# A change to a kernel

A Trainium2 kernel in raw Bass. Each change is traced through the code before it is run; then its result is given, and at the end why.

## The inputs

From the reference program:

~~~python
kernel_name = 'mk_sandwich_d2_jaxref_r8_4eff46'
~~~

The reference program's inputs, by name, type and shape:

~~~text
L0_attn_x: float32 [2, 512, 512]
L0_attn_codes_attn: int32 [4, 512, 512]
L0_attn_scales_attn: float32 [4, 512, 8]
L0_attn_codes_gu: int32 [2, 1792, 512]
L0_attn_scales_gu: float32 [2, 1792, 8]
L0_attn_codes_down: int32 [512, 1792]
L0_attn_scales_down: float32 [512, 28]
L0_attn_lora_A_h: float32 [6, 16, 512]
L0_attn_lora_A_down: float32 [16, 1792]
L0_attn_lora_B_attn: float32 [4, 512, 16]
L0_attn_lora_B_gu: float32 [2, 1792, 16]
L0_attn_lora_B_down: float32 [512, 16]
L0_ffn_W_base: float32 [512, 512]
L0_ffn_b_base: float32 [512]
L0_ffn_W_router: float32 [8, 512]
L0_ffn_b_router: float32 [8]
L0_ffn_lora_A: float32 [8, 512, 16]
L0_ffn_lora_B: float32 [8, 16, 512]
L1_attn_Wqkv: float32 [512, 544]
L1_attn_Wo: float32 [512, 512]
L1_ffn_W_gate: float32 [512, 8]
L1_ffn_b_gate: float32 [8]
L1_ffn_W_e: float32 [8, 512, 512]
L1_ffn_b_e: float32 [8, 512]
~~~

## The kernel

This version passes the check below. Parts that the changes do not touch are left out, as marked.

~~~python
from contextlib import ExitStack
import concourse.bass as bass
from concourse import mybir
F32 = mybir.dt.float32
F16 = mybir.dt.float16
BF16 = mybir.dt.bfloat16
I32 = mybir.dt.int32
U32 = mybir.dt.uint32
ALU = mybir.AluOpType
ACT = mybir.ActivationFunctionType
AX_X = mybir.AxisListType.X
P = 128
T = 1024
TT = T // P
D = 512
KC = D // P
HF = T // 512
INTER = 1792
OC = INTER // P
HEADS, HD = 32, 16
NE = 8
R = 16
WSCALE = 256.0
EPS = 1e-5
NEG = -1e30
# ... lines 26 to 29 left out
LA = {"qk": 0, "v": 512, "o": 1024, "gu": 1536, "down": 2048}
LA_N = 2048 + INTER
LB = {"qk": 0, "v": 512, "o": 1024, "gu": 1536, "down": 1536 + 2 * INTER}
LB_N = 2048 + 2 * INTER
N_ATTN, N_GU, N_DOWN = 8, 14, 7
N_HU = N_ATTN + N_GU + N_DOWN
def nf4_line(i, j):
    s = (NF4[j] - NF4[i]) / (j - i)
    return s, NF4[i] - s * i
POS = [nf4_line(8, 9), nf4_line(10, 11), nf4_line(12, 13), nf4_line(14, 15)]
MINUS = [tuple(-a for a in nf4_line(i, i + 1)) for i in (6, 4, 2, 0)]
class Ring:
    def __init__(self, sem, name, slots, keys):
        self.slots = slots
        self.n = len(slots)
        self.index = {k: i for i, k in enumerate(keys)}
        assert len(self.index) == len(keys)
        self.full_sems = [sem(f"{name}_full{s}") for s in range(self.n)]
        self.free_sems = [sem(f"{name}_free{s}") for s in range(self.n)]
    def at(self, key):
        return self.slots[self.index[key] % self.n]
    def full(self, key):
        return self.full_sems[self.index[key] % self.n]
    def free(self, key):
        return self.free_sems[self.index[key] % self.n]
    def wait_free(self, eng, key):
        use = self.index[key] // self.n
        if use:
            eng.wait_ge(self.free(key), use)
    def wait_full(self, eng, key):
        eng.wait_ge(self.full(key), self.index[key] // self.n + 1)
    def wait_read(self, eng, key):
        eng.wait_ge(self.free(key), self.index[key] // self.n + 1)
    def wait_all_free(self, eng):
        total = len(self.index)
        for s in range(self.n):
            uses = (total - s + self.n - 1) // self.n
            if uses:
                eng.wait_ge(self.free_sems[s], uses)
def sandwich(nc, I, out):
    ctx = ExitStack()
    with ctx:
        sems = {}
        def S(name):
            if name not in sems:
                sems[name] = ctx.enter_context(nc.semaphore(name))
            return sems[name]
        ARENA = 207 * 1024
        arena = ctx.enter_context(nc.sbuf_tensor("arena", [P, ARENA // 4], F32))
        K = 1024
        def at(offset, cols, dt=F32):
            size = cols * {F32: 4, I32: 4, U32: 4, F16: 2, BF16: 2}[dt]
            assert offset % 4 == 0 and size % 4 == 0 and offset + size <= ARENA, (offset, size)
            v = arena[:, offset // 4:(offset + size) // 4]
            return v if dt == F32 else v.bitcast(dt)
        def grid(offset, a, b, dt=F32):
            return at(offset, a * b, dt).rearrange("p (a b) -> p a b", a=a)
        X = grid(0, TT, D)
        M16 = [grid(0, KC, T, F16), grid(8 * K, KC, T, F16)]
        SG = grid(0, 4, 512)
        HFULL = grid(8 * K, 4, 512)
        XT = [grid(16 * K, KC, T, F16), grid(24 * K, KC, T, F16)]
        GUW = [[grid(o * K, KC, 512, F16) for o in halves_at]
               for halves_at in ((96, 100), (88, 92), (64, 68), (16, 20), (24, 28), (72, 100), (16, 20))]
        X1T = [grid(32 * K, KC, T, F16), grid(40 * K, KC, T, F16)]
        XN_A = grid(32 * K, 4, D)
        H16 = [grid(48 * K, OC, T, F16), grid(76 * K, OC, T, F16)]
        MW = [grid(48 * K, KC, D, F16), grid(52 * K, KC, D, F16)]
        OW = [grid(56 * K, KC, D, F16), grid(60 * K, KC, D, F16)]
        L32 = at(64 * K, LA_N + LB_N)
        DW = [grid(104 * K, OC, D, F16), grid(118 * K, OC, D, F16)]
        MSUM = grid(104 * K, KC, D)
        PB = grid(132 * K, 4, 1024)
        NB = grid(148 * K, 2, 1024)
        LN_ = grid(156 * K, 3, 1024)
        CODES = grid(168 * K, 2, 1024, I32)
        SC = grid(176 * K, 2, 1024)
        L16 = at(184 * K, LA_N + LB_N, F16)
        STAGE = [at(132 * K, 2048), at(140 * K, 2048)]
        PT4 = at(132 * K, 4096).rearrange("p (s h t) -> p s h t", s=2, h=4)
        XN_C = grid(132 * K, 2, D)
        YN_B = grid(136 * K, 2, D)
        XN_B = grid(148 * K, 2, D)
        YN = grid(152 * K, 2, D)
        OT = grid(148 * K, 2, D)
        STAGE_E = [at(156 * K, 2048), at(164 * K, 2048)]
        o = 156 * K
        BW = [grid(o, KC, D, F16), grid(o + 4 * K, KC, D, F16)]
        o += 8 * K
        QW = [grid(o, KC, D, F16), grid(o + 4 * K, KC, D, F16)]
        o += 8 * K
        WOW = [grid(o, KC, D, F16), grid(o + 4 * K, KC, D, F16)]
        o += 8 * K
        BE = at(o, NE * D, F16)
        o += 8 * K
        RN = NE + NE * R
        RW = [grid(o, KC, RN, F16), grid(o + KC * RN * 2, KC, RN, F16)]
        o += KC * RN * 4
        LBW = [at(o, D, F16), at(o + K, D, F16)]
        o += 2 * K
        BB = at(o, D, F16)
        o += K
        KW = [grid(o, KC, P, F16), grid(o + K, KC, P, F16)]
        o += 2 * K
        VW = [grid(o, KC, HD, F16), grid(o + KC * HD * 2, KC, HD, F16)]
        o += KC * HD * 4
        GW = [grid(o, KC, NE, F16), grid(o + KC * NE * 2, KC, NE, F16)]
        o += KC * NE * 4
        assert o <= 199 * K
        HWF = grid(o, 2, P)
        o += K
        RSB = grid(o + K, 2, RN)
        HWT = grid(o, 2, 2 * P, F16)
# ... lines 143 to 145 left out
        IDF = at(o, P)
# ... lines 147 to 149 left out
        ONES = at(o, P, F16)
        o += 2 * P
        IDB = at(o, P, BF16)
        o += 2 * P
        MASKQ = at(o, P, BF16)
        o += 2 * P
        MASKK = at(o, P, BF16)
        o += 2 * P
        SMALL = at(o, (ARENA - o) // 4)
        so = [0]
        def small(a, b=1):
            v = SMALL[:, so[0]:so[0] + a * b].rearrange("p (a b) -> p a b", a=a)
            so[0] += a * b
            return v
        norms = [(s, w) for s in "ABCD" for w in "xy"]
        slots = {k: 4 if k == ("A", "x") else 2 for k in norms}
        STAT = {k: small(slots[k], 6) for k in norms}
        MV = {k: small(slots[k], 2) for k in norms}
        SD = {k: small(slots[k], 1) for k in norms}
        RS = {k: small(slots[k], 1) for k in norms}
        NM = {k: small(slots[k], 1) for k in norms}
        EPSX = small(1, 1)[:, 0, :]
        EPSY = small(1, 1)[:, 0, :]
        RB = small(1, NE)[:, 0, :]
        GB = small(1, NE)[:, 0, :]
        INVK = small(1, NE)[:, 0, :]
        CUM = small(3, 4 + NE)
        ZB = small(6, NE)
        GS = small(TT, NE)
        LT = small(NE, NE)
        CMP = small(2, NE * NE)
        QX = [grid(32 * K + 32 * K * b, HEADS, 512, F16) for b in range(HF)]
        ATTN = grid(96 * K, TT, D)
        Q16 = [grid(112 * K, KC, T, F16), grid(120 * K, KC, T, F16)]
        K16 = [at(128 * K, T, F16), at(130 * K, T, F16)]
        KX = at(201 * K, T, F16)
        V1 = grid(152 * K, TT, 32)
        MX = grid(153 * K, TT, HEADS)
        MROW = at(154 * K, T, F16)
        RDEN = grid(128 * K, 2, 16)
        EW = [[grid((o + 4 * h) * K, KC, D, F16) for h in range(2)] for o in (112, 120, 32, 40, 48, 56, 64, 72)]
        YACC = grid(80 * K, 2, D)
        YE = grid(84 * K, 2, D)
        YZ = grid(88 * K, 2, D)
        psum = ctx.enter_context(nc.psum_tensor("psum", [P, 8, 512], F32))
        def banks(first, count, each=1):
            return [psum[:, i, :] if each == 1 else psum[:, i:i + each, :] for i in range(first, first + count * each, each)]
        j_hf = [(j, hf) for j in range(KC) for hf in range(HF)]
# ... lines 198 to 204 left out
        ring_b = Ring(S, "mix", banks(2, 4), range(TT))
        STEPS_B = TT + 6
        small_tiles = []
        for s in range(STEPS_B):
            small_tiles += [("TC", s - 6)] if 0 <= s - 6 < TT else []
            small_tiles += [("TB", s - 2), ("r", s - 2)] if 0 <= s - 2 < TT else []
            small_tiles += [("H", s - 3)] if 0 <= s - 3 < TT else []
        ring_s = Ring(S, "small", banks(6, 2), small_tiles)
        proj = [[("k", b)] + [("v", 4 * b + i) for i in range(4)] + [("q", j, b) for j in range(KC)] for b in range(HF)]
        ring_p = Ring(S, "proj", banks(0, 2), proj[0] + proj[1])
        proj_split = [key for p in proj for key in p if key[0] != "v"]
        proj_at = {TT + 2: proj[0][:5], TT + 3: proj[0][5:7], TT + 4: proj[0][7:]}
        max_tiles = []
        for tt in range(TT):
            max_tiles += [(tt, h) for h in range(HEADS)] + [(tt, "t")]
        ring_max = Ring(S, "max", banks(0, 2), max_tiles)
        score_tiles = [(b, hg, j, hp) for b in range(HF) for hg in range(8) for j in range(4) for hp in range(2)]
        ring_sc = Ring(S, "score", banks(2, 2, 2), score_tiles)
        groups = [(b, hg) for b in range(HF) for hg in range(8)]
        ring_pv = Ring(S, "pv", banks(6, 2), [k for g in groups for k in (("pv", *g), ("pt", *g))])
        STEPS_D = TT + 3
# ... lines 226 to 239 left out
        NW = len(pieces) - NE
        N_FIRST = 4
        def stage(i):
            if i >= NW:
                q = i - NW
                return STAGE_E[q % 2], S(f"stage_e{q % 2}"), q // 2 + 1, i - 2 if q >= 2 else None
            if i >= N_FIRST:
                return STAGE[1], S("stage1"), N_FIRST // 2 + i - N_FIRST + 1, i - 1
            return STAGE[i % 2], S(f"stage{i % 2}"), i // 2 + 1, i - 2 if i >= 2 else None
# ... lines 249 to 266 left out
        STEPS_A = N_HU + 2
        assert max(taken_at) < STEPS_A
        def two_tiles(i):
            return range(2 * i, 2 * i + 2) if 0 <= i < TT // 2 else ()
        def flat(v):
            return v.rearrange("p a b -> p (a b)") if len(v.shape) == 3 else v
        def cols(n):
            return n // 2, n % 2
        def hu_weight(n, half):
            if n < N_ATTN:
                m, kh = cols(n)
                return (OW if m == 3 else MW)[half][:, 2 * kh:2 * kh + 2, :]
            if n < N_ATTN + N_GU:
                c, kh = cols(n - N_ATTN)
                return GUW[c][half][:, 2 * kh:2 * kh + 2, :]
            j = 2 * (n - N_ATTN - N_GU)
            return DW[half][:, j:j + 2, :]
        def n_scale_dmas(n):
            return sum(2 if i >= N_ATTN + N_GU else 1 for i in range(n % 2, n + 1, 2))
        q_dram = [nc.dram_tensor(f"q_half{i}", (D, T), F16, kind="Internal").ap() for i in range(2)]
        k_dram = [nc.dram_tensor(f"k_half{i}", (HD, T), F16, kind="Internal").ap() for i in range(2)]
        m_dram = nc.dram_tensor("minus_max", (HEADS, T), F16, kind="Internal").ap()
# ... lines 289 to 338 left out
            def load_piece(i):
                name, src, n, _ = pieces[i]
                slot, loaded, _, previous = stage(i)
                if previous is None:
                    if i < NW:
                        sp.wait_ge(S("w_low"), N_HU - 4)
                else:
                    sp.wait_ge(S("piece"), previous + 1)
                sp.dma_start(slot[:, 0:n], src).then_inc(loaded, 16)
# ... lines 348 to 390 left out
            def scaled(n):
                pool.wait_ge(S("table"), n + 1)
                pool.wait_ge(S(f"scales{n % 2}"), 16 * n_scale_dmas(n))
                v = PB[:, n % 4, :].rearrange("p (k o) -> p k o", k=2)
                dst = MSUM[:, 2 * n:2 * n + 2, :] if n < 2 else v
                sc = SC[:, n % 2, :]
                s = sc.rearrange("p (k o) -> p k o", k=2) if n >= N_ATTN + N_GU else \
                    sc[:, 0:512].rearrange("p (a o) -> p a o", a=1).to_broadcast([P, 2, 512])
                nc.gpsimd.tensor_tensor(dst, v, s, ALU.mult).then_inc(S("scaled"), 1)
            def low(n):
                pool.wait_ge(S("w_high"), n - 3)
                nc.gpsimd.tensor_tensor(hu_weight(n, 1), PB[:, n % 4, :].rearrange("p (k o) -> p k o", k=2),
                                        hu_weight(n, 0), ALU.subtract).then_inc(S("w_low"), 1)
            n_low = [0]
            def lora_low(c_first, c_last):
                (a0, b0), (a1, b1) = c_first, c_last
                for p0, n_p, c0, c1 in ((32, 32, a0, a1), (96, 32, a0, a1), (64, 64, LA_N + b0, LA_N + b1)):
                    v16, v32 = L16[p0:p0 + n_p, c0:c1], L32[p0:p0 + n_p, c0:c1]
                    nc.gpsimd.tensor_tensor(v16, v32, v16, ALU.subtract).then_inc(S("lora_low"), 1)
                    n_low[0] += 1
                    pool.wait_ge(S("lora_low"), n_low[0])
# ... lines 412 to 444 left out
        def _(act):
            def ln_out(s, tt, src, eps, out_tile, sig):
                act.wait_ge(S(s + "y_stat"), 4 * tt + 2)
                nc.scalar.activation(SD[s, "y"][:, tt % 2, :], MV[s, "y"][:, tt % 2, 1:2], ACT.Sqrt, bias=eps).then_inc(S(s + "y_sd"), 1)
                act.wait_ge(S(s + "y_stat"), 4 * tt + 4)
                if tt >= 2:
                    act.wait_ge(S(s + "x_new"), tt - 1)
                nc.scalar.activation(out_tile, src, ACT.Identity, bias=NM[s, "y"][:, tt % 2, :],
                                     scale=RS[s, "y"][:, tt % 2, :]).then_inc(sig, 1)
            def ln_in_sd(s, tt):
                act.wait_ge(S(s + "x_stat"), 4 * tt + 2)
                nc.scalar.activation(SD[s, "x"][:, tt % 2, :], MV[s, "x"][:, tt % 2, 1:2], ACT.Sqrt, bias=EPS).then_inc(S(s + "x_sd"), 1)
            def ln_in(s, tt, xn, ring, key):
                act.wait_ge(S(s + "x_stat"), 4 * tt + 4)
                if tt >= 2:
                    ring.wait_full(act, key(tt - 2))
                nc.scalar.activation(xn[:, tt % 2, :], X[:, tt, :], ACT.Identity, bias=NM[s, "x"][:, tt % 2, :],
                                     scale=RS[s, "x"][:, tt % 2, :]).then_inc(S(s + "xn"), 1)
            def high(dst, src, scale, sig):
                nc.scalar.activation(dst, src, ACT.Copy, scale=scale).then_inc(sig, 1)
            def t_high(s, tt, ring, key):
                ring.wait_full(act, key)
                high(XT[0][:, :, P * tt:P * tt + P], ring.at(key).rearrange("p (k t) -> p k t", k=KC), 1.0, S(s + "t_high"))
# ... lines 468 to 537 left out
            def piece_high(i):
                name, src, n, dst = pieces[i]
                slot, loaded, count, _ = stage(i)
                act.wait_ge(loaded, 16 * count)
                d = flat(dst[0]) if isinstance(dst, list) else dst
                high(d, slot[:, 0:n], WSCALE, S("piece_high"))
            for i in range(N_FIRST):
                piece_high(i)
            def take_projection(key):
                ring_p.wait_full(act, key)
                if key[0] == "v":
                    if key[1] == 0:
                        act.wait_ge(S("v1_ones"), 2)
                    nc.scalar.activation(V1[:, key[1], 0:HD], ring_p.at(key)[:, 0:HD], ACT.Copy,
                                         scale=1 / WSCALE).then_inc(ring_p.free(key), 1)
                elif key[0] == "k":
                    high(K16[0][:, 512 * key[1]:512 * key[1] + 512], ring_p.at(key), HD ** -0.5 / WSCALE, S("proj_high"))
                else:
                    high(Q16[0][:, key[1], 512 * key[2]:512 * key[2] + 512], ring_p.at(key), 1 / WSCALE, S("proj_high"))
            for s in range(STEPS_B):
                if 0 <= s - 4 < TT:
                    t = s - 4
                    ring_s.wait_full(act, ("H", t))
                    high(HWT[:, t % 2, 0:P], ring_s.at(("H", t))[:, 0:P], 1.0, S("hw_high"))
                if 0 <= s - 6 < TT:
# ... lines 563 to 572 left out
                if 0 <= t < TT:
                    ring_b.wait_full(act, t)
                    ln_out("B", t, ring_b.at(t), EPS * WSCALE ** 2, YN_B[:, t % 2, :], ring_b.free(t))
                    ln_in_sd("C", t)
                    ln_in("C", t, XN_C, ring_s, lambda i: ("TC", i))
                if 0 <= s - 2 < TT:
                    t = s - 2
                    ring_s.wait_full(act, ("r", t))
                    if t >= 2:
                        act.wait_ge(S("hw"), t - 1)
                    nc.scalar.activation(RSB[:, t % 2, :], ring_s.at(("r", t))[:, 0:RN], ACT.Copy,
                                         scale=1 / WSCALE).then_inc(ring_s.free(("r", t)), 1)
                if 2 <= s < 2 + NW - N_FIRST:
                    piece_high(N_FIRST + s - 2)
                for key in proj_at.get(s, []):
                    take_projection(key)
            for key in proj[1]:
                take_projection(key)
            def minus_max(tt):
                ring_max.wait_full(act, (tt, "t"))
                nc.scalar.activation(MROW[0:HEADS, P * tt:P * tt + P], ring_max.at((tt, "t"))[0:HEADS, 0:P],
                                     ACT.Copy, scale=-1.0).then_inc(ring_max.free((tt, "t")), 1)
            def probs(b, hg, j):
                i = (b * 8 + hg) * 4 + j
                w = 512 - P * j
                if i >= 2:
                    pb, phg, pj = (i - 2) // 32, (i - 2) // 4 % 8, (i - 2) % 4
                    if pj == 3:
                        ring_pv.wait_full(act, ("pv", pb, phg))
                    else:
                        act.wait_ge(S("pv_done"), 3 * (pb * 8 + phg) + pj + 1)
                for hp in range(2):
                    ring_sc.wait_full(act, (b, hg, j, hp))
                    nc.scalar.activation(PT4[:, i % 2, 2 * hp:2 * hp + 2, 0:w], ring_sc.at((b, hg, j, hp))[:, :, 0:w],
                                         ACT.Exp).then_inc(ring_sc.free((b, hg, j, hp)), 1)
            for tt in range(4):
                minus_max(tt)
            for b in range(HF):
                for hg in range(8):
                    for j in range(4):
                        probs(b, hg, j)
                    if b == 1 and hg < NE - 2:
                        if hg == 0:
                            act.wait_ge(S("qk_out0"), 16 * (2 + 2 * KC))
                            act.wait_ge(S("qk_out1"), 16 * (2 + 2 * KC))
                        if hg == 2:
                            ring_sc.wait_full(act, (0, 7, 3, 1))
                        piece_high(NW + hg)
                    if b == 0 and hg % 2 == 1:
                        minus_max(4 + hg // 2)
            def a_high(tt):
                ring_tail.wait_full(act, ("aT", tt))
                high(XT[0][:, :, P * tt:P * tt + P], ring_tail.at(("aT", tt)).rearrange("p (k t) -> p k t", k=KC), 1.0, S("a_high"))
            def last_ln(tt):
                act.wait_ge(S("Dy_stat"), 4 * tt + 2)
                nc.scalar.activation(SD["D", "y"][:, tt % 2, :], MV["D", "y"][:, tt % 2, 1:2], ACT.Sqrt, bias=EPS).then_inc(S("Dy_sd"), 1)
                act.wait_ge(S("Dy_stat"), 4 * tt + 4)
                if tt >= 2:
                    act.wait_ge(S("Dx_new"), tt - 1)
                nc.scalar.activation(YZ[:, tt % 2, :], YACC[:, tt % 2, :], ACT.Identity, bias=NM["D", "y"][:, tt % 2, :],
                                     scale=RS["D", "y"][:, tt % 2, :]).then_inc(S("Dyn"), 1)
            for s in range(STEPS_D):
                if s < TT:
                    a_high(s)
                if s < 2:
                    if s == 0:
                        ring_sc.wait_full(act, (1, 7, 3, 1))
                    piece_high(NW + NE - 2 + s)
                if 0 <= s - 2 < TT:
                    t_high("D", s - 2, ring_tail, ("TD", s - 2))
                t = s - 1
# ... lines 644 to 649 left out
                for e in range(NE if t >= 0 else 0):
# ... lines 651 to 658 left out
                    nc.scalar.activation(YE[:, i % 2, :] if e else YACC[:, t % 2, :], ring_tail.at(("e", e, t)),
                                         ACT.Relu, scale=GS[:, t, e:e + 1]).then_inc(ring_tail.free(("e", e, t)), 1)
                    if e == 2 and t:
                        last_ln(t - 1)
            last_ln(TT - 1)
        @block.vector
        def _(dve):
            V = nc.vector
            def stats(s, w, tt, src):
                i = tt % 2
                done = S(s + w + "_stat")
                V.bn_stats(STAT[s, w][:, i, :], src).then_inc(done, 1)
                dve.wait_ge(done, 4 * tt + 1)
                V.bn_aggr(MV[s, w][:, i, :], STAT[s, w][:, i, :]).then_inc(done, 1)
                dve.wait_ge(S(s + w + "_sd"), tt + 1)
                V.reciprocal(RS[s, w][:, i, :], SD[s, w][:, i, :]).then_inc(done, 1)
                dve.wait_ge(done, 4 * tt + 3)
                V.scalar_tensor_tensor(out=NM[s, w][:, i, :], in0=MV[s, w][:, i, 0:1], scalar=-1.0, in1=RS[s, w][:, i, :],
                                       op0=ALU.mult, op1=ALU.mult).then_inc(done, 1)
            def add_residual(s, tt, yn):
                V.tensor_tensor(X[:, tt, :], X[:, tt, :], yn[:, tt % 2, :], ALU.add).then_inc(S(s + "x_new"), 1)
                dve.wait_ge(S(s + "x_new"), tt + 1)
            def low(dst, src, scale, hi, sig):
                V.scalar_tensor_tensor(out=dst, in0=src, scalar=scale, in1=hi, op0=ALU.mult,
                                       op1=ALU.subtract).then_inc(sig, 1)
            def t_low(s, tt, ring, key):
                cols_ = slice(P * tt, P * tt + P)
                dve.wait_ge(S(s + "t_high"), tt + 1)
                low(XT[1][:, :, cols_], ring.at(key).rearrange("p (k t) -> p k t", k=KC), 1.0,
                    XT[0][:, :, cols_], ring.free(key))
            V.memset(L32[:, LA_N:LA_N + LB_N], 0.0).then_inc(S("lora_zero_b"), 1)
            V.memset(CUM, 0.0).then_inc(S("cum_zero"), 1)
            def fold(n):
                for i in range(2, 8):
                    k = 6 * n + i - 2
                    acc = NB[:, n % 2, :] if i % 2 else PB[:, n % 4, :]
                    dve.wait_ge(S("line"), 8 * n + i + 1)
                    if i >= 4:
                        dve.wait_ge(S("fold"), k - 1)
                    V.tensor_tensor(acc, acc, LN_[:, k % 3, :], ALU.max).then_inc(S("fold"), 1)
                dve.wait_ge(S("fold"), 6 * n + 6)
                V.tensor_tensor(PB[:, n % 4, :], PB[:, n % 4, :], NB[:, n % 2, :], ALU.subtract).then_inc(S("table"), 1)
# ... lines 701 to 714 left out
            for n in range(STEPS_A):
# ... lines 716 to 721 left out
                for tt in two_tiles(n - 1):
# ... lines 723 to 726 left out
                    V.scalar_tensor_tensor(out=NM["A", "x"][:, i, :], in0=MV["A", "x"][:, i, 0:1], scalar=-1.0,
                                           in1=RS["A", "x"][:, i, :], op0=ALU.mult, op1=ALU.mult).then_inc(S("Ax_norm"), 1)
                for tt in two_tiles(n):
                    if tt % 4 == 0:
# ... lines 731 to 734 left out
                for kind, j, hf in taken_at.get(n, []):
# ... lines 736 to 744 left out
                    else:
# ... lines 746 to 750 left out
                        V.scalar_tensor_tensor(out=HFULL[:, i % 4, :], in0=ring_main.at(u), scalar=1 / WSCALE,
                                               in1=SG[:, i % 4, :], op0=ALU.mult, op1=ALU.mult).then_inc(ring_main.free(u), 1)
            def piece_low(i):
                name, src, n, dst = pieces[i]
                dve.wait_ge(S("piece_high"), i + 1)
                if isinstance(dst, list):
                    low(flat(dst[1]), stage(i)[0][:, 0:n], WSCALE, flat(dst[0]), S("piece"))
                else:
                    low(dst[32:64, :], stage(i)[0][32:64, 0:n], WSCALE, dst[32:64, :], S("piece"))
            for i in range(N_FIRST):
                piece_low(i)
            def split_projection(key):
                i = proj_split.index(key)
                dve.wait_ge(S("proj_high"), i + 1)
                if key[0] == "k":
                    c = slice(512 * key[1], 512 * key[1] + 512)
                    low(K16[1][:, c], ring_p.at(key), HD ** -0.5 / WSCALE, K16[0][:, c], ring_p.free(key))
                else:
                    c = slice(512 * key[2], 512 * key[2] + 512)
                    low(Q16[1][:, key[1], c], ring_p.at(key), 1 / WSCALE, Q16[0][:, key[1], c], ring_p.free(key))
            def sparsemax(t):
                z, zs, f, tau, w = (ZB[:, i, :] for i in range(5))
                count = [8 * t]
                def done(ins):
                    count[0] += 1
                    ins.then_inc(S("sparse"), 1)
                    dve.wait_ge(S("sparse"), count[0])
                ring_s.wait_read(dve, ("r", t))
                r = RSB[:, t % 2, :]
                if t == 0:
# ... lines 781 to 790 left out
                if t >= 2:
                    ring_s.wait_full(dve, ("H", t - 2))
                V.tensor_tensor(HWF[:, t % 2, :].rearrange("p (e r) -> p e r", e=NE),
                                r[:, NE:RN].rearrange("p (e r) -> p e r", e=NE),
                                w.rearrange("p (e a) -> p e a", a=1).to_broadcast([P, NE, R]), ALU.mult).then_inc(S("hw"), 1)
            dve.wait_ge(S("x_again0"), 16)
            dve.wait_ge(S("x_again1"), 16)
            for s in range(STEPS_B):
# ... lines 799 to 816 left out
                if 0 <= t < TT:
                    ring_b.wait_full(dve, t)
                    stats("B", "y", t, ring_b.at(t))
                    ring_b.wait_read(dve, t)
                    add_residual("B", t, YN_B)
                    stats("C", "x", t, X[:, t, :])
# ... lines 823 to 827 left out
                for key in proj_at.get(s, []):
                    if key[0] != "v":
                        split_projection(key)
            for key in proj[1]:
                if key[0] != "v":
                    split_projection(key)
            def row_max(tt, h):
                ring_max.wait_full(dve, (tt, h))
                V.tensor_reduce(MX[:, tt, h:h + 1], ring_max.at((tt, h))[:, 0:P * (tt % 4 + 1)], AX_X,
                                ALU.max).then_inc(ring_max.free((tt, h)), 1)
            def sums(b, hg):
                i = b * 8 + hg
                ring_pv.wait_full(dve, ("pv", b, hg))
                if i >= 2:
                    ring_pv.wait_full(dve, ("pt", *groups[i - 2]))
                V.tensor_copy(OT[:, i % 2, :], ring_pv.at(("pv", b, hg))).then_inc(ring_pv.free(("pv", b, hg)), 1)
            def divide(b, hg):
                i = b * 8 + hg
                ring_pv.wait_full(dve, ("pt", b, hg))
                pt = ring_pv.at(("pt", b, hg)).rearrange("p (g d) -> p g d", d=32)
                V.reciprocal(RDEN[:, i % 2, :].rearrange("p (g a) -> p g a", a=1), pt[:, :, HD:HD + 1]).then_inc(S("rden"), 1)
                dve.wait_ge(S("rden"), i + 1)
                for qt in range(4):
                    o_ = ATTN[:, 4 * b + qt, 64 * hg:64 * hg + 64].rearrange("p (h d) -> p h d", d=HD)
                    ins = V.tensor_tensor(o_, pt[:, 4 * qt:4 * qt + 4, 0:HD],
                                          RDEN[:, i % 2, 4 * qt:4 * qt + 4].rearrange("p (g a) -> p g a", a=1)
                                          .to_broadcast([P, 4, HD]), ALU.mult)
                    ins.then_inc(ring_pv.free(("pt", b, hg)) if qt == 3 else S("divided"), 1)
            for tt in range(4):
                for h in range(HEADS):
                    row_max(tt, h)
            for b in range(HF):
                for hg in range(8):
                    i = b * 8 + hg
# ... lines 862 to 868 left out
                    if i >= 2:
                        divide(*groups[i - 2])
                    if b == 1 and hg < NE - 2:
                        piece_low(NW + hg)
            sums(*groups[-1])
            divide(*groups[-2])
            divide(*groups[-1])
            def gate(tt):
                count = [6 * tt]
                def done(ins):
                    count[0] += 1
                    ins.then_inc(S("rank"), 1)
                    dve.wait_ge(S("rank"), count[0])
                z, rank = ZB[:, 5, :], ZB[:, 0, :]
                a, b_ = (CMP[:, i, :].rearrange("p (e j) -> p e j", e=NE) for i in range(2))
# ... lines 884 to 886 left out
                V.scalar_tensor_tensor(out=z, in0=ring_tail.at(("z", tt))[:, 0:NE], scalar=1 / WSCALE, in1=GB,
                                       op0=ALU.mult, op1=ALU.add).then_inc(ring_tail.free(("z", tt)), 1)
                ring_tail.wait_read(dve, ("z", tt))
                done(V.tensor_tensor(a, zj, ze, ALU.is_gt))
# ... lines 891 to 896 left out
            def last(tt):
                dve.wait_ge(S("acc"), (NE - 1) * (tt + 1))
                stats("D", "y", tt, YACC[:, tt % 2, :])
                dve.wait_ge(S("Dyn"), tt + 1)
                add_residual("D", tt, YZ)
            for s in range(STEPS_D):
# ... lines 903 to 905 left out
                    low(XT[1][:, :, cols_], ring_tail.at(("aT", s)).rearrange("p (k t) -> p k t", k=KC), 1.0,
                        XT[0][:, :, cols_], ring_tail.free(("aT", s)))
                if s < 2:
                    piece_low(NW + NE - 2 + s)
                if 0 <= s - 2 < TT:
                    t_low("D", s - 2, ring_tail, ("TD", s - 2))
                t = s - 1
# ... lines 913 to 934 left out
        def _(pe):
            mm = nc.tensor.matmul
            def transposes(ring, key, src):
                ring.wait_free(pe, key)
                for k in range(KC):
                    ins = nc.tensor.transpose(ring.at(key)[:, P * k:P * k + P], src[:, P * k:P * k + P], IDF)
                ins.then_inc(ring.full(key), 1)
            def product(dst, lhs, rhs, more=()):
                pairs = [(l[a], r[b]) for l, r in zip(lhs, rhs) for a, b in ((0, 0), (0, 1), (1, 0))]
                pairs += list(more)
                for i, (l, r) in enumerate(pairs):
                    ins = mm(dst, l, r, start=(i == 0), stop=(i == len(pairs) - 1))
                return ins
            def halves(w, k, c):
                return w[0][:, k, c], w[1][:, k, c]
# ... lines 950 to 969 left out
            def weights_ready(n):
                if waited["w"] < n - 3:
                    waited["w"] = n - 3
                    pe.wait_ge(S("w_low"), n - 3)
# ... lines 974 to 1016 left out
            def project(key):
                ring_p.wait_free(pe, key)
                if key[0] == "v":
                    dst, w, x = ring_p.at(key)[:, 0:HD], (VW, slice(0, HD)), slice(P * key[1], P * key[1] + P)
                elif key[0] == "k":
                    dst, w, x = ring_p.at(key), (KW, slice(0, P)), slice(512 * key[1], 512 * key[1] + 512)
                else:
                    dst, w, x = ring_p.at(key), (QW, slice(P * key[1], P * key[1] + P)), slice(512 * key[2], 512 * key[2] + 512)
                ws = [halves(w[0], k, w[1]) for k in range(KC)]
                xs = [halves(XT, k, x) for k in range(KC)]
                lhs, rhs = (xs, ws) if key[0] == "v" else (ws, xs)
                product(dst, lhs, rhs).then_inc(ring_p.full(key), 1)
            for s in range(STEPS_B):
# ... lines 1030 to 1048 left out
                if 0 <= t < TT:
                    tile = slice(P * t, P * t + P)
                    if t == 0:
                        pe.wait_ge(S("piece"), N_FIRST)
                    ring_s.wait_read(pe, ("TB", t))
                    ring_s.wait_free(pe, ("r", t))
                    product(ring_s.at(("r", t))[:, 0:RN], [halves(XT, k, tile) for k in range(KC)],
                            [halves(RW, k, slice(0, RN)) for k in range(KC)]).then_inc(ring_s.full(("r", t)), 1)
                    ring_b.wait_free(pe, t)
                    dst = ring_b.at(t)
                    i = 0
# ... lines 1060 to 1065 left out
                if 0 <= t < TT:
                    pe.wait_ge(S("hw"), t + 1)
                    ring_s.wait_free(pe, ("H", t))
                    nc.tensor.transpose(ring_s.at(("H", t))[:, 0:P], HWF[:, t % 2, :], IDF).then_inc(ring_s.full(("H", t)), 1)
                t = s - 4
                if 0 <= t < TT:
                    ring_s.wait_read(pe, ("H", t))
                    dst = ring_b.at(t)
                    hi, lo = HWT[:, t % 2, 0:P], HWT[:, t % 2, P:2 * P]
                    mm(dst, hi, LBW[0], start=False, stop=False)
                    mm(dst, hi, LBW[1], start=False, stop=False)
                    mm(dst, lo, LBW[0], start=False, stop=True).then_inc(ring_b.full(t), 1)
                if s in proj_at:
                    if s == TT + 2:
                        ring_d.wait_all_free(pe)
                        pe.wait_ge(S("piece"), NW)
                        for t in range(4):
                            ring_s.wait_read(pe, ("TC", t))
                    for key in proj_at[s]:
                        project(key)
            ring_b.wait_all_free(pe)
            ring_s.wait_all_free(pe)
            for key in proj[1]:
                project(key)
            ring_p.wait_all_free(pe)
            def max_scores(tt, h):
                b, qt = tt // 4, tt % 4
                key = (tt, h)
                w = P * (qt + 1)
                ring_max.wait_free(pe, key)
                q = QX[b][:, h, P * qt:P * qt + P]
                mm(ring_max.at(key)[:, 0:w], q, KX[:, 512 * b:512 * b + w], start=True, stop=True)
                mm(ring_max.at(key)[:, w - P:w], IDB, MASKQ, start=False, stop=True,
                   skip_group_check=True).then_inc(ring_max.full(key), 1)
            def max_transpose(tt):
                key = (tt, "t")
                for h in (HEADS - 2, HEADS - 1):
                    ring_max.wait_read(pe, (tt, h))
                ring_max.wait_free(pe, key)
                nc.tensor.transpose(ring_max.at(key)[0:HEADS, 0:P], MX[:, tt, :], IDF).then_inc(ring_max.full(key), 1)
            def score(b, hg, j):
                w = 512 - P * j
                for hp in range(2):
                    key = (b, hg, j, hp)
                    ring_sc.wait_free(pe, key)
                    for i in range(2):
                        h = 4 * hg + 2 * hp + i
                        dst = ring_sc.at(key)[:, i, :]
                        mm(dst[:, 0:w], KX[:, 512 * b + P * j:512 * b + P * j + P], QX[b][:, h, P * j:512], start=True, stop=True)
                        ins = mm(dst[:, 0:P], IDB, MASKK, start=False, stop=True, skip_group_check=True)
                    ins.then_inc(ring_sc.full(key), 1)
            def weigh(b, hg, j):
                i = (b * 8 + hg) * 4 + j
                w = 512 - P * j
                key = ("pv", b, hg)
                if j == 0:
                    ring_pv.wait_free(pe, key)
                for hp in range(2):
                    ring_sc.wait_read(pe, (b, hg, j, hp))
                for h in range(4):
                    ins = mm(ring_pv.at(key)[32 * h:32 * h + 32, P * j:512], V1[:, 4 * b + j, :], PT4[:, i % 2, h, 0:w],
                             start=(j == 0), stop=(j == 3), skip_group_check=True)
                    if h == 3:
                        ins.then_inc(ring_pv.full(key) if j == 3 else S("pv_done"), 1)
            def turn(b, hg):
                key = ("pt", b, hg)
                i = b * 8 + hg
                ring_pv.wait_free(pe, key)
                ring_pv.wait_read(pe, ("pv", b, hg))
                for qt in range(4):
                    ins = nc.tensor.transpose(ring_pv.at(key)[:, P * qt:P * qt + P], OT[:, i % 2, P * qt:P * qt + P], IDF)
                ins.then_inc(ring_pv.full(key), 1)
            pe.wait_ge(S("masks"), 3)
            pe.wait_ge(S("qx0"), 16 * (2 + 4 + 4 * KC))
            for tt in range(4):
                for h in range(HEADS):
                    max_scores(tt, h)
                max_transpose(tt)
            pe.wait_ge(S("qx1"), 16 * (1 + 4 + 4 * KC))
            for b in range(HF):
                if b == 0:
                    pe.wait_ge(S("m_in0"), 64)
                else:
                    pe.wait_ge(S("m_in1"), 64)
                for hg in range(8):
                    for j in range(4):
                        if b == 0:
# ... lines 1153 to 1162 left out
                        turn(*groups[b * 8 + hg - 1])
            weigh(HF - 1, 7, 3)
            turn(HF - 1, 7)
            ring_max.wait_all_free(pe)
            ring_sc.wait_all_free(pe)
            ring_pv.wait_all_free(pe)
            for s in range(STEPS_D):
                if s < TT:
# ... lines 1171 to 1176 left out
                if t == 0:
                    pe.wait_ge(S("piece"), NW + NE)
                for e in range(NE if t >= 0 else 0):
                    key = ("e", e, t)
                    ring_tail.wait_free(pe, key)
                    product(ring_tail.at(key), [halves(XT, k, slice(P * t, P * t + P)) for k in range(KC)],
                            [halves(EW[e], k, slice(0, D)) for k in range(KC)],
                            [(ONES, BE[:, D * e:D * e + D])]).then_inc(ring_tail.full(key), 1)
                t = s - 2
                if 0 <= t < TT:
# ... lines 1187 to 1189 left out
                    product(ring_tail.at(key)[:, 0:NE], [halves(XT, k, slice(P * t, P * t + P)) for k in range(KC)],
                            [halves(GW, k, slice(0, NE)) for k in range(KC)]).then_inc(ring_tail.full(key), 1)
                t = s
                if t < TT:
# ... lines 1194 to 1196 left out
                    product(ring_tail.at(key), [halves(XT, k, slice(P * t, P * t + P)) for k in range(KC)],
                            [halves(WOW, k, slice(0, D)) for k in range(KC)]).then_inc(ring_tail.full(key), 1)
def broadcast(src, n):
    if len(src.shape) == 1:
        src = src.rearrange("(a o) -> a o", a=1)
    rows, width = src.shape
    return bass.AP(tensor=src.tensor, offset=src.offset, ap=[list(src.ap[0]), [0, n], list(src.ap[1])])
def repeat(src, n):
    return bass.AP(tensor=src.tensor, offset=src.offset, ap=[[0, n], list(src.ap[0]), list(src.ap[1])])
def kernel(**inputs):
# ... lines 1207 to 1211 left out
    def rows(w):
        return w[perm].reshape(KC, P, -1).transpose(1, 0, 2).reshape(P, -1)
    def plain_rows(w):
        return w.reshape(-1, P, w.shape[-1]).transpose(1, 0, 2).reshape(P, -1)
    def bias_rows(b):
        t = np.zeros((P, b.shape[-1]), np.float32)
        t[0] = t[32] = b
        return t
# ... lines 1220 to 1226 left out
    A, B = a["L0_attn_lora_A_h"], a["L0_attn_lora_B_attn"]
# ... lines 1228 to 1240 left out
    alibi_k[0] = alibi_k[3] = np.tile(pos, HF)
# ... lines 1242 to 1244 left out
    data = {
# ... lines 1246 to 1260 left out
        "w_q": rows(wqkv[:, :D]), "w_k": rows(np.tile(wqkv[:, D:D + HD], (1, NE))), "w_v": rows(wqkv[:, D + HD:]),
# ... lines 1262 to 1266 left out
        "ones_rows": ones_rows, "inv_k": np.tile((1.0 / np.arange(1, NE + 1)).astype(np.float32), (P, 1)),
        "before": np.tile(np.tril(np.ones((NE, NE), np.float32), -1).reshape(1, -1), (P, 1)),
# ... lines 1269 to 1272 left out
    for name, v in data.items():
        arrays[f"in_{name}"] = np.ascontiguousarray(v)
        handles[name] = nc.dram_tensor(f"in_{name}", arrays[f"in_{name}"].shape, mybir.dt.from_np(v.dtype), kind="ExternalInput").ap()
    out = nc.dram_tensor("out", (P, TT, D), F32, kind="ExternalOutput").ap()
# ... lines 1277 to 1283 left out
~~~

## The check

Each version is built for the chip and then run in the instruction-level simulator with its race detector on. The run must end, and the outputs must be finite and agree with the reference within bounds. A version can fail by a data race, a semaphore race, a deadlock, NaN or inf, wrong values, a read of memory that it has not written, or a refusal by the build. The simulator fills memory that was never written with NaN and refuses most reads of bytes that still belong to an earlier tile.

## Change 1, to the kernel above

~~~diff
--- before.py
+++ after.py
@@ -213,13 +213,16 @@
         proj = [[("k", b)] + [("v", 4 * b + i) for i in range(4)] + [("q", j, b) for j in range(KC)] for b in range(HF)]
         ring_p = Ring(S, "proj", banks(0, 2), proj[0] + proj[1])
         proj_split = [key for p in proj for key in p if key[0] != "v"]
-        proj_at = {TT + 2: proj[0][:5], TT + 3: proj[0][5:7], TT + 4: proj[0][7:]}
+        proj_at = {TT + 2: proj[0]}
         max_tiles = []
         for tt in range(TT):
             max_tiles += [(tt, h) for h in range(HEADS)] + [(tt, "t")]
-        ring_max = Ring(S, "max", banks(0, 2), max_tiles)
-        score_tiles = [(b, hg, j, hp) for b in range(HF) for hg in range(8) for j in range(4) for hp in range(2)]
-        ring_sc = Ring(S, "score", banks(2, 2, 2), score_tiles)
+        ring_max = Ring(S, "max", banks(4, 2), max_tiles)
+        score_tiles = [[(b, hg, j, hp) for hg in range(8) for j in range(4) for hp in range(2)] for b in range(HF)]
+        ring_sc = [Ring(S, "score0", banks(0, 2, 2), score_tiles[0]), Ring(S, "score1", banks(0, 3, 2), score_tiles[1])]
+        N_BETWEEN = 8
+        between = [(i // HEADS, i % HEADS) for i in range(N_BETWEEN * len(proj[1]))]
+        alone = [(tt, h) for tt in range(4) for h in range(HEADS)][len(between):]
         groups = [(b, hg) for b in range(HF) for hg in range(8)]
         ring_pv = Ring(S, "pv", banks(6, 2), [k for g in groups for k in (("pv", *g), ("pt", *g))])
         STEPS_D = TT + 3
@@ -602,22 +605,15 @@
                     else:
                         act.wait_ge(S("pv_done"), 3 * (pb * 8 + phg) + pj + 1)
                 for hp in range(2):
-                    ring_sc.wait_full(act, (b, hg, j, hp))
-                    nc.scalar.activation(PT4[:, i % 2, 2 * hp:2 * hp + 2, 0:w], ring_sc.at((b, hg, j, hp))[:, :, 0:w],
-                                         ACT.Exp).then_inc(ring_sc.free((b, hg, j, hp)), 1)
+                    ring_sc[b].wait_full(act, (b, hg, j, hp))
+                    nc.scalar.activation(PT4[:, i % 2, 2 * hp:2 * hp + 2, 0:w], ring_sc[b].at((b, hg, j, hp))[:, :, 0:w],
+                                         ACT.Exp).then_inc(ring_sc[b].free((b, hg, j, hp)), 1)
             for tt in range(4):
                 minus_max(tt)
             for b in range(HF):
                 for hg in range(8):
                     for j in range(4):
                         probs(b, hg, j)
-                    if b == 1 and hg < NE - 2:
-                        if hg == 0:
-                            act.wait_ge(S("qk_out0"), 16 * (2 + 2 * KC))
-                            act.wait_ge(S("qk_out1"), 16 * (2 + 2 * KC))
-                        if hg == 2:
-                            ring_sc.wait_full(act, (0, 7, 3, 1))
-                        piece_high(NW + hg)
                     if b == 0 and hg % 2 == 1:
                         minus_max(4 + hg // 2)
             def a_high(tt):
@@ -634,10 +630,6 @@
             for s in range(STEPS_D):
                 if s < TT:
                     a_high(s)
-                if s < 2:
-                    if s == 0:
-                        ring_sc.wait_full(act, (1, 7, 3, 1))
-                    piece_high(NW + NE - 2 + s)
                 if 0 <= s - 2 < TT:
                     t_high("D", s - 2, ring_tail, ("TD", s - 2))
                 t = s - 1
@@ -757,6 +749,19 @@
                     low(flat(dst[1]), stage(i)[0][:, 0:n], WSCALE, flat(dst[0]), S("piece"))
                 else:
                     low(dst[32:64, :], stage(i)[0][32:64, 0:n], WSCALE, dst[32:64, :], S("piece"))
+            def split_expert(e):
+                slot, loaded, count, _ = stage(NW + e)
+                dve.wait_ge(loaded, 16 * count)
+                if e == 0:
+                    dve.wait_ge(S("qk_out0"), 16 * (2 + 2 * KC))
+                    dve.wait_ge(S("qk_out1"), 16 * (2 + 2 * KC))
+                if e == 2:
+                    ring_sc[0].wait_full(dve, (0, 7, 3, 1))
+                if e == NE - 2:
+                    ring_sc[1].wait_full(dve, (1, 7, 3, 1))
+                V.tensor_scalar(flat(EW[e][0]), slot, WSCALE, None, ALU.mult).then_inc(S("expert_high"), 1)
+                dve.wait_ge(S("expert_high"), e + 1)
+                low(flat(EW[e][1]), slot, WSCALE, flat(EW[e][0]), S("piece"))
             for i in range(N_FIRST):
                 piece_low(i)
             def split_projection(key):
@@ -828,13 +833,15 @@
                 for key in proj_at.get(s, []):
                     if key[0] != "v":
                         split_projection(key)
-            for key in proj[1]:
-                if key[0] != "v":
-                    split_projection(key)
             def row_max(tt, h):
                 ring_max.wait_full(dve, (tt, h))
                 V.tensor_reduce(MX[:, tt, h:h + 1], ring_max.at((tt, h))[:, 0:P * (tt % 4 + 1)], AX_X,
                                 ALU.max).then_inc(ring_max.free((tt, h)), 1)
+            for i, key in enumerate(proj[1]):
+                if key[0] != "v":
+                    split_projection(key)
+                for t in between[N_BETWEEN * i:N_BETWEEN * (i + 1)]:
+                    row_max(*t)
             def sums(b, hg):
                 i = b * 8 + hg
                 ring_pv.wait_full(dve, ("pv", b, hg))
@@ -853,9 +860,8 @@
                                           RDEN[:, i % 2, 4 * qt:4 * qt + 4].rearrange("p (g a) -> p g a", a=1)
                                           .to_broadcast([P, 4, HD]), ALU.mult)
                     ins.then_inc(ring_pv.free(("pt", b, hg)) if qt == 3 else S("divided"), 1)
-            for tt in range(4):
-                for h in range(HEADS):
-                    row_max(tt, h)
+            for t in alone:
+                row_max(*t)
             for b in range(HF):
                 for hg in range(8):
                     i = b * 8 + hg
@@ -869,7 +875,7 @@
                     if i >= 2:
                         divide(*groups[i - 2])
                     if b == 1 and hg < NE - 2:
-                        piece_low(NW + hg)
+                        split_expert(hg)
             sums(*groups[-1])
             divide(*groups[-2])
             divide(*groups[-1])
@@ -906,7 +912,7 @@
                     low(XT[1][:, :, cols_], ring_tail.at(("aT", s)).rearrange("p (k t) -> p k t", k=KC), 1.0,
                         XT[0][:, :, cols_], ring_tail.free(("aT", s)))
                 if s < 2:
-                    piece_low(NW + NE - 2 + s)
+                    split_expert(NE - 2 + s)
                 if 0 <= s - 2 < TT:
                     t_low("D", s - 2, ring_tail, ("TD", s - 2))
                 t = s - 1
@@ -1083,11 +1089,6 @@
                             ring_s.wait_read(pe, ("TC", t))
                     for key in proj_at[s]:
                         project(key)
-            ring_b.wait_all_free(pe)
-            ring_s.wait_all_free(pe)
-            for key in proj[1]:
-                project(key)
-            ring_p.wait_all_free(pe)
             def max_scores(tt, h):
                 b, qt = tt // 4, tt % 4
                 key = (tt, h)
@@ -1107,13 +1108,13 @@
                 w = 512 - P * j
                 for hp in range(2):
                     key = (b, hg, j, hp)
-                    ring_sc.wait_free(pe, key)
+                    ring_sc[b].wait_free(pe, key)
                     for i in range(2):
                         h = 4 * hg + 2 * hp + i
-                        dst = ring_sc.at(key)[:, i, :]
+                        dst = ring_sc[b].at(key)[:, i, :]
                         mm(dst[:, 0:w], KX[:, 512 * b + P * j:512 * b + P * j + P], QX[b][:, h, P * j:512], start=True, stop=True)
                         ins = mm(dst[:, 0:P], IDB, MASKK, start=False, stop=True, skip_group_check=True)
-                    ins.then_inc(ring_sc.full(key), 1)
+                    ins.then_inc(ring_sc[b].full(key), 1)
             def weigh(b, hg, j):
                 i = (b * 8 + hg) * 4 + j
                 w = 512 - P * j
@@ -1121,7 +1122,7 @@
                 if j == 0:
                     ring_pv.wait_free(pe, key)
                 for hp in range(2):
-                    ring_sc.wait_read(pe, (b, hg, j, hp))
+                    ring_sc[b].wait_read(pe, (b, hg, j, hp))
                 for h in range(4):
                     ins = mm(ring_pv.at(key)[32 * h:32 * h + 32, P * j:512], V1[:, 4 * b + j, :], PT4[:, i % 2, h, 0:w],
                              start=(j == 0), stop=(j == 3), skip_group_check=True)
@@ -1135,18 +1136,30 @@
                 for qt in range(4):
                     ins = nc.tensor.transpose(ring_pv.at(key)[:, P * qt:P * qt + P], OT[:, i % 2, P * qt:P * qt + P], IDF)
                 ins.then_inc(ring_pv.full(key), 1)
-            pe.wait_ge(S("masks"), 3)
-            pe.wait_ge(S("qx0"), 16 * (2 + 4 + 4 * KC))
-            for tt in range(4):
-                for h in range(HEADS):
+            ring_b.wait_all_free(pe)
+            for t in range(4, TT):
+                ring_s.wait_read(pe, ("TC", t))
+            for i, key in enumerate(proj[1]):
+                project(key)
+                if i == 0:
+                    pe.wait_ge(S("masks"), 3)
+                    pe.wait_ge(S("qx0"), 16 * (2 + 4 + 4 * KC))
+                for tt, h in between[N_BETWEEN * i:N_BETWEEN * (i + 1)]:
                     max_scores(tt, h)
-                max_transpose(tt)
+                    if h == HEADS - 1:
+                        max_transpose(tt)
+            for tt, h in alone:
+                max_scores(tt, h)
+                if h == HEADS - 1:
+                    max_transpose(tt)
+            ring_p.wait_all_free(pe)
+            ring_s.wait_all_free(pe)
             pe.wait_ge(S("qx1"), 16 * (1 + 4 + 4 * KC))
             for b in range(HF):
-                if b == 0:
-                    pe.wait_ge(S("m_in0"), 64)
-                else:
-                    pe.wait_ge(S("m_in1"), 64)
+                pe.wait_ge(S(f"m_in{b}"), 64)
+                if b:
+                    ring_sc[0].wait_all_free(pe)
+                    ring_max.wait_all_free(pe)
                 for hg in range(8):
                     for j in range(4):
                         if b == 0:
@@ -1163,8 +1176,7 @@
                         turn(*groups[b * 8 + hg - 1])
             weigh(HF - 1, 7, 3)
             turn(HF - 1, 7)
-            ring_max.wait_all_free(pe)
-            ring_sc.wait_all_free(pe)
+            ring_sc[1].wait_all_free(pe)
             ring_pv.wait_all_free(pe)
             for s in range(STEPS_D):
                 if s < TT:
~~~

### Trace

1. Hunks in order.
 - The `proj_at` hunk puts all nine `proj[0]` keys at step TT + 2 = 10.
 - `ring_max` moves from banks 0-1 to banks 4-5. `ring_sc` becomes two rings: score0 on banks 0-3 (two slots of two banks) and score1 on banks 0-5 (three slots). `between` and `alone` are new lists.
 - ACT: `probs` indexes `ring_sc[b]`, and both `piece_high` calls for experts go, with their waits on `qk_out0`, `qk_out1` and score full.
 - DVE: `split_expert` is new, with semaphore `expert_high`. `row_max` calls are interleaved with `split_projection` for `proj[1]`. `piece_low` becomes `split_expert` in two places.
 - PE: the block that ran all of `proj[1]` between ring waits goes. The projections are interleaved with `max_scores` and `max_transpose`, and the waits on masks, `qx0`, `ring_p`, `ring_s`, `ring_sc` and `ring_max` move.

2. Sizes of the new lists. `proj[1]` is k, four v, four q: ("k",1), ("v",4), ("v",5), ("v",6), ("v",7), ("q",0,1), ("q",1,1), ("q",2,1), ("q",3,1), which is 9 keys. `between` has 8*9 = 72 entries: (0,0)..(0,31), (1,0)..(1,31), (2,0)..(2,7). `alone` is the 128 tiles from position 72 on, so it starts at (2,8) and ends at (3,31). Together they cover each tile of the first half once, and `max_tiles` has the same order. The indexing is consistent.

3. Banks at the first max tile. Does `ring_max` on banks 4-5 meet `ring_b`, on banks 2-5? PE issues `ring_b.wait_all_free(pe)` before the loop, so the readers have finished. `ring_p` keeps banks 0-1 and `ring_s` banks 6-7, so max tiles are disjoint from both. Score0 on banks 0-3 follows `ring_p.wait_all_free(pe)`, and pv on banks 6-7 follows `ring_s.wait_all_free(pe)`. No conflict here.

4. Score1 on banks 0-5: its third slot lies on banks 4-5, those of `ring_max`. With b = 1 the lines `ring_sc[0].wait_all_free(pe)` and `ring_max.wait_all_free(pe)` come before the first `score(1, ...)` unless a score is issued early in the partly hidden loop. Those loop lines are left out, so nothing is claimed beyond the printed waits.

5. Order of the three engines across the interleaved loop. Can every wait be met? PE, at i = 0: `project(("k",1))`, waits for masks and `qx0`, then `max_scores` (0,0)..(0,7). At i = 1: ("v",4), then (0,8)..(0,15). At i = 2: ("v",5), then (0,16)..(0,23). At i = 3: ("v",6), then (0,24)..(0,31), and because h = 31 = HEADS - 1, `max_transpose(0)`.
 DVE follows the same order: split of ("k",1), eight `row_max`, nothing for v keys but eight `row_max` each. Through i = 3 it frees all 32 tiles of tt = 0.
 The source lines of the `qx0` DMAs are left out. Their requirement is only on half 0 by name, so they are taken as completing; the question now is what follows.

6. ACT's order. It is not altered by the diff: after the STEPS_B loop comes `for key in proj[1]: take_projection(key)`, all nine keys, and only then, after the definitions, `for tt in range(4): minus_max(tt)`. Each `take_projection` begins with `ring_p.wait_full(act, key)`. So `minus_max(0)` is issued only after PE has filled ("q",3,1), the ninth key. An engine takes its waits in queue order, and the Trainium skill describes the ScalarE queue as strict FIFO, so `minus_max(0)` cannot pass ahead.

7. Who frees the transpose tile? `max_transpose(0)` writes `ring_max.at((0,"t"))`. Its only free increment is in `minus_max`: `.then_inc(ring_max.free((tt, "t")), 1)`, on ACT. Index of (0,"t") is 32, slot 0. (1,0) is index 33, slot 1; (1,1) is index 34, slot 0.

8. PE at i = 4: `project(("v",7))`. In `ring_p` the index is 9 + 4 = 13, slot 1, use 6. It needs the earlier six slot-1 keys freed, indices 1,3,5,7,9,11. Indices 9 and 11 are ("k",1) and ("v",5), whose frees come from DVE's split and ACT's copy, both available. The project goes through.
 Then `max_scores(1,0)`: `wait_free` with use 33 // 2 = 16 on free_sems[1]. Odd indices 1..31 are sixteen `row_max` increments, so it passes.
 Then `max_scores(1,1)`: `wait_free` with use 34 // 2 = 17 on free_sems[0]. Increments on that semaphore: even indices 0..30, sixteen of them from DVE, and index 32 from `minus_max(0)`. Without ACT the value stays at 16. PE stops at >= 17.

9. Can ACT reach `minus_max(0)` from here? ACT takes ("k",1), then ("v",4), ("v",5), ("v",6), ("v",7), whose full increments have arrived. The next is ("q",0,1), ring_p index 14, slot 0, full value 14 // 2 + 1 = 8. PE issues `project(("q",0,1))` only at i = 5, after the eight `max_scores` of i = 4. PE is stopped at the second of them. ACT waits for PE's project; PE waits for ACT's `minus_max(0)`. DVE then waits in `row_max(1,1)` on a full that never comes.

10. Could any other increment meet the PE wait? The semaphore is max_free0, made once for `ring_max`. Its only increments in printed code are in `row_max` and `minus_max`. Later `row_max` calls on slot 0 need tiles that PE has not written. In the old order PE ran all of `proj[1]` before the first max tile, so ACT had passed `take_projection` by then. The cycle is closed whatever the timing.

11. Remaining places, briefly. `proj_at` at step 10: PE needs TC 0..3 read, and these are copied in earlier steps (TC is s - 6), so there is no cycle visible. ACT and DVE follow the same `proj_at` list after their TC work.

12. `split_expert`: `V.tensor_scalar` reads a [P, 2048] F32 SBUF slot and writes 4*512 = 2048 F16, legal for VectorE. The wait on `expert_high` at e + 1 orders the high part before `low` reads it, since the skill says the DRAIN does not make a same-engine read-after-write safe. `loaded` is waited at 16 * count. The removed waits `qk_out0`, `qk_out1`, score full at e == 2 and at e == NE - 2 reappear on DVE. The load of the next expert still waits on `piece`, incremented by the last reader of the slot. No fault is seen, and none of this code is reached.

13. Weighing. The PE/ACT cycle of steps 8 and 9 is certain on every schedule and rests on printed lines only. Nothing earlier in the printed code fails. The forecast is a run that stops with PE in `ring_max.wait_free` for (1,1) at 17, ACT in `ring_p.wait_full` for ("q",0,1), and DVE waiting on a full max tile.

Verdict before the run: it deadlocks (chance of passing: 3 in 100).

### Result

The version deadlocked.

~~~text
DeadlockException: Deadlock detected!
simulate(): machine quiescent with 64 timeline(s) still parked — deadlock:
  core 0 I-10295: parked on SemWait { wait: SyncWait { sync_type: semaphore, id: 96, ant_name: Some("barrier_Pool_Activation_PE_DVE_SP_gather"), wait_mode: sem_ge_imm, wait_value: Some(4), wait_reg: None }, receive_overhead_ns: 8 }
  core 0 I-1689: parked on SemWait { wait: SyncWait { sync_type: semaphore, id: 128, ant_name: Some("proj_full0"), wait_mode: sem_ge_imm, wait_value: Some(8), wait_reg: None }, receive_overhead_ns: 8 }
  core 0 I-307: parked on SemWait { wait: SyncWait { sync_type: semaphore, id: 130, ant_name: Some("proj_free0"), wait_mode: sem_ge_imm, wait_value: Some(8), wait_reg: None }, receive_overhead_ns: 0 }
[cut]
~~~

## Trying a fix

Steps 8 and 9 found it: `proj_full0` at 8 is ACT's wait for ("q",0,1). `proj_free0` at 8 is likely a left-out reader of that key; PE's line is cut. ACT must run `minus_max(0)` and `minus_max(1)` between projections, as PE does.

~~~diff
--- before.py
+++ after.py
@@ -590,6 +590,4 @@
                 for key in proj_at.get(s, []):
                     take_projection(key)
-            for key in proj[1]:
-                take_projection(key)
             def minus_max(tt):
                 ring_max.wait_full(act, (tt, "t"))
@@ -609,6 +607,12 @@
                     nc.scalar.activation(PT4[:, i % 2, 2 * hp:2 * hp + 2, 0:w], ring_sc[b].at((b, hg, j, hp))[:, :, 0:w],
                                          ACT.Exp).then_inc(ring_sc[b].free((b, hg, j, hp)), 1)
-            for tt in range(4):
-                minus_max(tt)
+            for i, key in enumerate(proj[1]):
+                take_projection(key)
+                for tt, h in between[N_BETWEEN * i:N_BETWEEN * (i + 1)]:
+                    if h == HEADS - 1:
+                        minus_max(tt)
+            for tt, h in alone:
+                if h == HEADS - 1:
+                    minus_max(tt)
             for b in range(HF):
                 for hg in range(8):
~~~

ACT now frees (0,"t") after ("v",6) and (1,"t") after ("q",2,1), in PE's order, so (1,1) and (2,1) get their slots and no projection is held back. Tiles 2 and 3 follow ("q",3,1). Each row tile is still turned once. The remaining risk is a fault behind the deadlock: the three-slot score ring, `split_expert`, or left-out waits beside them. Chance of passing: 84 in 100.

The patched version passed the check.

The patched version passed; it was not run on a chip. It cures the cycle and gives up nothing of the interleaving. "ACT must run `minus_max(0)` and `minus_max(1)` between projections" is too strong: PE projects ("q",3,1) before it needs a slot for (2,1), so `minus_max(1)` could follow that projection. No run tested that later place. The reader named for `proj_free0` is a guess at left-out lines.

## Why change 1 failed

The rule comes from the code: each engine's wait sits in its program order ahead of the increment that the other needs. Before the change PE had no max tile between the projections, so the projections ACT took first never depended on `minus_max`. The cycle needs no particular timing: the sequencer sits at a wait, so a chip would hang too (not run).

The trace in hindsight. The forecast was right as far as the message shows, which is ACT's place; no line for PE or DVE at these waits is printed. Steps 6 to 9 decided it: step 8 gives the count and step 9 the value for ("q",0,1).

Step 5 took the `qx0` DMAs as completing although their source lines are left out. The message agrees: ACT is parked at the fifth projection past ("k",1), having taken ("v",7), which PE reaches only after passing the `qx0` wait at i = 0.

Step 4 left open a score of half 1 issued early onto banks 4-5. The patched version keeps those rings, and its pass gives no sign of a conflict. Step 12's `split_expert` also stands unchanged there, and was now reached.

Step 2 gives `alone` as 128 tiles. It holds the 56 of the 128 that follow the 72 in `between`; its first and last tile are given rightly.

To carry over. When one engine's loop is interleaved with work on a second ring, walk every engine that frees a slot of that ring in its own program order, and count the increments on each slot's semaphore. At each wait for a free slot, see that the release it counts does not sit behind a wait for something that the waiting engine does only later; begin with releases from an engine whose order was not changed.
